# A change to a kernel

A Trainium2 kernel in Tile for eight cores. Each change is traced through the code before it is run; then its result is given, and at the end why.

## The inputs

From the reference program:

~~~python
kernel_name = 'mk_macaron_d2_jaxref_r4_25161d'
~~~

The reference program's inputs, by name, type and shape, before any split over the cores:

~~~text
L0_attn_x: bfloat16 [4, 512, 512]
L0_attn_qkv: bfloat16 [512, 1536]
L0_attn_o_proj: bfloat16 [512, 512]
L0_attn_gamma: bfloat16 [512]
L0_attn_beta: bfloat16 [512]
L0_ffn_W1: bfloat16 [2048, 512]
L0_ffn_W2: bfloat16 [512, 2048]
L0_ffn_W3: bfloat16 [2048, 512]
L1_attn_B: bfloat16 [256, 512]
L1_attn_C: bfloat16 [512, 256]
L1_attn_D: bfloat16 [512]
L1_ffn_gate_w: bfloat16 [1408, 512]
L1_ffn_up_w: bfloat16 [1408, 512]
L1_ffn_down_w: bfloat16 [512, 1408]
L1_ffn_gate_s: bfloat16 [1408]
L1_ffn_up_s: bfloat16 [1408]
L1_ffn_down_s: bfloat16 [512]
~~~

## The kernel

This version passes the check below. Lines that stand in the diff are not repeated here, as marked.

~~~python
import numpy as np
import ml_dtypes
import concourse.bass as bass
from concourse import mybir
from concourse.replica_groups import get_hbm_peer
BF = mybir.dt.bfloat16
F32 = mybir.dt.float32
ALU = mybir.AluOpType
ACT = mybir.ActivationFunctionType
AX = mybir.AxisListType
P = 128
D = 512
EPS = 1e-5
MASKED = -1e30
ALL = ("core_a", "core_b", "hbm")
GROUPS = [list(range(8))]
def input_shard_spec():
    return {
        "L0_attn_x": (("core_a", "core_b"), None, None),
        "L0_ffn_W1": (ALL, None),
        "L0_ffn_W2": (ALL, None),
        "L0_ffn_W3": (ALL, None),
        "L0_attn_o_proj": (None, "hbm"),
        "L1_attn_B": (ALL, None),
        "L1_attn_C": (ALL, None),
        "L1_ffn_gate_w": (ALL, None),
        "L1_ffn_up_w": (ALL, None),
        "L1_ffn_down_w": (ALL, None),
        "L1_ffn_gate_s": (ALL,),
        "L1_ffn_up_s": (ALL,),
        "L1_ffn_down_s": (ALL,),
    }
def _hadamard(n):
    h = np.ones((1, 1), np.float32)
    while h.shape[0] < n:
        h = np.block([[h, h], [h, -h]])
    return h
def _tables():
    ident = np.eye(P, dtype=np.float32)
    had = _hadamard(P)
    had16 = np.kron(np.eye(8, dtype=np.float32), _hadamard(16))
    const = np.concatenate([ident, had, had16], axis=1).astype(ml_dtypes.bfloat16)
    tri = np.where(np.arange(P)[None, :] <= np.arange(P)[:, None], 0.0, MASKED)
    zero = np.zeros((P, P))
    dead = np.full((P, P), MASKED)
    rows = []
    for h in range(2):
        rows.append(
            np.concatenate(
                [tri, zero if h else dead, zero, tri, zero, dead if h else zero], axis=1
            )
        )
    mask = np.concatenate(rows, axis=0).astype(ml_dtypes.bfloat16)
    return const, mask
def kernel(tc, ins, outs):
    nc = tc.nc
    out = outs[0]
    ins = {k: v[tuple(slice(None) for _ in v.shape)] for k, v in ins.items()}
    const_np, mask_np = _tables()
    const_d = nc.inline_tensor(const_np, name="k_const")
    mask_d = nc.inline_tensor(mask_np, name="k_mask")
    import contextlib
    with contextlib.ExitStack() as es:
        wp = es.enter_context(tc.sbuf_pool(name="wp", bufs=1))
        sp = es.enter_context(tc.sbuf_pool(name="sp", bufs=2))
# ... lines 66 to 72 stand in the diff
        nc.scalar.dma_start(out=w3n[:], in_=ins["L0_ffn_W3"].rearrange("(k p) d -> p k d", p=P))
        const = wp.tile([P, 3 * P], BF, name="const")
        nc.sync.dma_start(out=const[:], in_=const_d[:, :])
        ident = const[:, 0:P]
        had = const[:, P : 2 * P]
        had16 = const[:, 2 * P : 3 * P]
        w2n = wp.tile([P, 8, P], BF, name="w2n", tag="w2n")
        nc.sync.dma_start(
            out=w2n[:], in_=ins["L0_ffn_W2"].flatten().rearrange("(j p l) -> p j l", j=8, p=P)
        )
        pid_sc = nc.scalar.partition_id()
        h_sc = nc.scalar.snap(pid_sc % 2)
        x_in = ins["L0_attn_x"]
        xb = [wp.tile([P, D], BF, name=f"xb{t}") for t in range(2)]
        nc.scalar.dma_start(out=xb[0][:], in_=x_in[0, bass.ds(h_sc * P, P), :])
        nc.scalar.dma_start(out=xb[1][:], in_=x_in[0, bass.ds(384 - h_sc * P, P), :])
        half2 = wp.tile([P, 2], F32, name="half2")
        nc.gpsimd.memset(half2[:], -0.5)
        half = half2[:, 0:1]
        srow = wp.tile([16, P], BF, name="srow")
        nc.gpsimd.memset(srow[:], 0.0)
        m13 = [wp.tile([P, 1024], BF, name=f"m13_{k}", tag=f"m13_{k}") for k in range(2)]
        W13 = [wp.tile([P, 8, 2, 4, P], BF, name=f"W13_{k}") for k in range(2)]
        m2 = wp.tile([P, 16, 64], BF, name="m2")
        W2g = wp.tile([P, 8, 16, 64], BF, name="W2g")
        NI = 176
        mgu = wp.tile([P, 8, NI], BF, name="mgu")
        GU = wp.tile([P, 8, 8, NI], BF, name="GU")
        NM = 1472
        mm = wp.tile([P, NM], BF, name="mm")
        MM = wp.tile([P, 8, NM], BF, name="MM")
# ... lines 104 to 325 stand in the diff
        BTc = wp.tile([P, 4, 8, 32], BF, name="BTc", tag="wk")
# ... lines 327 to 393 stand in the diff
                    kvp[t][:], kv[t][:], remote_sem=cc.sems[5 + t], pid=peer.peer_pid,
                    routing_id=peer.peer_routing_id, dma_engine_mask=peer.peer_dma_mask,
# ... lines 396 to 425 stand in the diff
                    )
            sm = sp.tile([P, 4, P], F32, name="sm", tag="tmpf")
            nc.vector.tensor_tensor(
                out=sm[:, 0:nk, :], in0=sps[:, 0:nk, :],
                in1=mk.rearrange("p (a b) -> p a b", b=P), op=ALU.add,
            )
            nm = sp.tile([P, 1], F32, name="nm")
# ... lines 433 to 465 stand in the diff
                    nc.tensor.matmul(
                        pst[:, m, :], lhsT=BTf[:, k, m * P : (m + 1) * P], rhs=zT[:, k, :],
                        start=k == 0, stop=k == 3,
# ... lines 469 to 504 stand in the diff
~~~

## The check

Each version is built for the chip and then run in the instruction-level simulator with its race detector on. The run must end, and the outputs must be finite and agree with the reference within bounds. A version can fail by a data race, a semaphore race, a deadlock, NaN or inf, wrong values, a read of memory that it has not written, or a refusal by the build. The simulator fills memory that was never written with NaN and refuses most reads of bytes that still belong to an earlier tile. Tile gives a tile its slot at its first write; tiles of one tag take their slots in the order in which the code first writes them, while other ready work may be reordered; a deadlock over slots is found when the kernel is built.

## Change 1, to the kernel above

~~~diff
--- before.py
+++ after.py
@@ -66,7 +66,7 @@
         ps = es.enter_context(tc.psum_pool(name="ps", bufs=2))
         def psum(tag, shape, dt=F32):
             return ps.tile(shape, dt, name=f"ps_{tag}", tag=tag)
-        es.enter_context(tc.manual_schedule(engines={mybir.EngineType.Pool}))
+        es.enter_context(tc.manual_schedule())
         w1n = wp.tile([P, 2, D], BF, name="w1n", tag="w1n")
         nc.sync.dma_start(out=w1n[:], in_=ins["L0_ffn_W1"].rearrange("(k p) d -> p k d", p=P))
         w3n = wp.tile([P, 2, D], BF, name="w3n", tag="w3n")
@@ -104,222 +104,247 @@
         kvp = [wp.tile([P, 8, P], BF, name=f"kvp{t}") for t in range(2)]
         oall = [wp.tile([P, 8, D], BF, name=f"oall{t}") for t in range(2)]
         shared = [W13[0][:], W13[1][:], W2g[:], GU[:], MM[:]] + [w[:] for w in kvp + oall]
-        cc = es.enter_context(tc.collective(replica_groups=GROUPS, shared_outs=shared, sems=11))
+        cc = es.enter_context(tc.collective(replica_groups=GROUPS, shared_outs=shared, sems=12))
         flat = "R p f -> S p R f"
         def gather(i, dst, src, acq):
             inc = cc.remote_dma_broadcast_einops(dst, src, remote_sem=cc.sems[i], repeat=flat)
             cc.wait_inc(cc.sems[i], inc, acquire=[acq])
-        for hk in range(2):
-            pt = psum("tp", [P, 8, P], BF)
-            for w, src in enumerate((w1n, w3n)):
-                for dk in range(4):
-                    nc.tensor.transpose(
-                        pt[:, w * 4 + dk, :], src[:, hk, dk * P : (dk + 1) * P], ident
-                    )
-            nc.vector.tensor_copy(m13[hk][:, 0:512], pt[:, 0:4, :].rearrange("p a b -> p (a b)"))
-            nc.scalar.copy(m13[hk][:, 512:1024], pt[:, 4:8, :].rearrange("p a b -> p (a b)"))
-        gather(0, W13[0][:].rearrange("p r a b c -> p r (a b c)"), m13[0][:], W13[0][:])
-        def later(shape, name, tag=None):
-            w = wp.tile(shape, BF, name=name, tag=tag or name)
-            nc.gpsimd.memset(w[0:1, 0:1] if len(shape) == 2 else w[0:1, 0:1, 0:1], 0.0)
-            return w
-        def on_sync():
-            p = nc.sync.partition_id()
-            return nc.sync.snap(p % 2), nc.sync.snap(p // 2)
-        h_sp, dk_sp = on_sync()
         qkv = ins["L0_attn_qkv"]
-        wqv = later([P, 3 * D], "wqv")
+        wo = wp.tile([P, 4, 256], BF, name="wo")
+        nc.sync.dma_start(out=wo[:], in_=ins["L0_attn_o_proj"].rearrange("(k p) n -> p k n", p=P))
+        pid_sp = nc.sync.partition_id()
+        h_sp, dk_sp = nc.sync.snap(pid_sp % 2), nc.sync.snap(pid_sp // 2)
+        wqv = wp.tile([P, 3 * D], BF, name="wqv")
         nc.sync.dma_start(out=wqv[:], in_=qkv[bass.ds(dk_sp * P, P), :])
-        wk = later([P, 2, D], "wk")
+        wk = wp.tile([P, 2, D], BF, name="wk", tag="wk")
         nc.sync.dma_start(
             out=wk[:], in_=qkv[bass.ds(h_sp * 256, 256), D : 2 * D].rearrange("(k p) n -> p k n", p=P)
         )
-        wo = later([P, 4, 256], "wo")
-        nc.sync.dma_start(out=wo[:], in_=ins["L0_attn_o_proj"].rearrange("(k p) n -> p k n", p=P))
-        dnn = later([64, 1408], "dnn")
+        dnn = wp.tile([64, 1408], BF, name="dnn")
         nc.sync.dma_start(out=dnn[:], in_=ins["L1_ffn_down_w"][:, :])
-        bn_ = later([32, D], "bn_")
+        bn_ = wp.tile([32, D], BF, name="bn_")
         nc.sync.dma_start(out=bn_[:], in_=ins["L1_attn_B"][:, :])
-        cn_ = later([64, 256], "cn_")
+        cn_ = wp.tile([64, 256], BF, name="cn_")
         nc.sync.dma_start(out=cn_[:], in_=ins["L1_attn_C"][:, :])
         nc.sync.dma_start(out=srow[0:4, :], in_=ins["L0_attn_gamma"].rearrange("(k p) -> k p", p=P))
         nc.sync.dma_start(out=srow[4:8, :], in_=ins["L0_attn_beta"].rearrange("(k p) -> k p", p=P))
         nc.sync.dma_start(out=srow[12:13, 0:64], in_=ins["L1_ffn_down_s"].unsqueeze(0))
-        gun = later([P, 4, D], "gun")
         for w, nm in enumerate(("gate", "up")):
             ss = ins[f"L1_ffn_{nm}_s"].unsqueeze(0)
             nc.sync.dma_start(out=srow[8 + 2 * w : 9 + 2 * w, :], in_=ss[:, 0:P])
             nc.sync.dma_start(out=srow[9 + 2 * w : 10 + 2 * w, 0:48], in_=ss[:, P:NI])
-            src = ins[f"L1_ffn_{nm}_w"]
-            nc.sync.dma_start(out=gun[:, 2 * w, :], in_=src[0:P, :])
-            nc.sync.dma_start(out=gun[0:48, 2 * w + 1, :], in_=src[P:NI, :])
+        gun = wp.tile([P, 4, D], BF, name="gun")
         mask = wp.tile([P, 768], BF, name="mask")
-        nc.sync.dma_start(out=mask[:], in_=mask_d[bass.ds(h_sp * P, P), :])
         dvec = wp.tile([P, D], BF, name="dvec")
-        nc.sync.dma_start(out=dvec[:], in_=ins["L1_attn_D"].partition_broadcast(P))
-        gather(1, W13[1][:].rearrange("p r a b c -> p r (a b c)"), m13[1][:], W13[1][:])
-        def ln_stats(x):
-            st = sp.tile([P, 6], F32, name="st")
-            nc.vector.bn_stats(out=st[:], in_=x)
+        def late_loads():
+            for w in (gun[0:1, 0:1, 0:1], mask[0:1, 0:1], dvec[0:1, 0:1]):
+                nc.gpsimd.memset(w, 0.0)
+            nc.sync.dma_start(out=mask[:], in_=mask_d[bass.ds(h_sp * P, P), :])
+            for w, nm in enumerate(("gate", "up")):
+                src = ins[f"L1_ffn_{nm}_w"]
+                nc.sync.dma_start(out=gun[:, 2 * w, :], in_=src[0:P, :])
+                nc.sync.dma_start(out=gun[0:48, 2 * w + 1, :], in_=src[P:NI, :])
+            nc.sync.dma_start(out=dvec[:], in_=ins["L1_attn_D"].partition_broadcast(P))
+        def ln_start(x, attn=False, split=True):
+            st = sp.tile([P, 2, 6], F32, name="st")
+            for i in range(2):
+                nc.vector.bn_stats(out=st[:, i, :], in_=x[:, i * 256 : (i + 1) * 256])
             mv = sp.tile([P, 2], F32, name="mv")
             nc.vector.bn_aggr(out=mv[:], in_=st[:])
-            ve = sp.tile([P, 1], F32, name="ve")
+            ve = sp.tile([P, 2], F32, name="ve")
+            n = 1
+            if attn:
+                nc.vector.tensor_scalar(
+                    out=ve[:, 0:1], in0=mv[:, 1:2], scalar1=1.0 + EPS, scalar2=EPS * EPS, op0=ALU.mult, op1=ALU.add
+                )
+                n = 2
             nc.vector.tensor_scalar(
-                out=ve[:], in0=mv[:, 1:2], scalar1=EPS, scalar2=None, op0=ALU.add
-            )
-            r = sp.tile([P, 1], F32, name="r")
-            nc.gpsimd.tensor_tensor(out=r[:], in0=ve[:], in1=half, op=ALU.pow)
+                out=ve[:, n - 1 : n], in0=mv[:, 1:2], scalar1=EPS, scalar2=None, op0=ALU.add
+            )
+            r = sp.tile([P, 2], F32, name="r")
+            nc.gpsimd.tensor_tensor(out=r[:, 0:n], in0=ve[:, 0:n], in1=half2[:, 0:n], op=ALU.pow)
             return mv, r
         def normalize(x, mv, r):
             z = sp.tile([P, D], BF, name="z")
             nc.vector.tensor_scalar(
-                out=z[:], in0=x, scalar1=mv[:, 0:1], scalar2=r[:], op0=ALU.subtract, op1=ALU.mult
+                out=z[:], in0=x, scalar1=mv[:, 0:1], scalar2=r[:, 0:1], op0=ALU.subtract, op1=ALU.mult
             )
             return z
-        def transpose(z, dst, gb=None):
+        def transpose(z):
             pt = psum("tp", [P, 4, P], BF)
             for k in range(4):
                 nc.tensor.transpose(pt[:, k, :], z[:, k * P : (k + 1) * P], ident)
-            if gb is None:
-                nc.vector.tensor_copy(dst[:, 0:4, :], pt[:])
-            else:
-                for k in range(4):
-                    nc.vector.tensor_scalar(
-                        out=dst[:, k, :], in0=pt[:, k, :], scalar1=gb[0][:, k : k + 1],
-                        scalar2=gb[1][:, k : k + 1], op0=ALU.mult, op1=ALU.add,
-                    )
-        def ln_T(x, nm):
-            mv, r = ln_stats(x)
+            return pt
+        def ln_T(x, t, first=False):
+            yield 0, 0, 0
+            mv, r = ln_start(x)
+            yield 0, 0.9, 0
             z = normalize(x, mv, r)
-            zT = sp.tile([P, 4, P], BF, name=f"zT{nm}")
-            transpose(z, zT)
+            yield 0.3, 0.6, 0
+            pt = transpose(z)
+            zT = sp.tile([P, 4, P], BF, name=f"zT{t}")
+            nc.vector.tensor_copy(zT[:], pt[:])
             return z, zT
-        def up(zT, nchunk, lhs, t):
+        def up(zT, nchunk, lhs, t, nb=(0, 0)):
             hid = wp.tile([P, 16, P], BF, name=f"hid{t}", tag=f"hid{t}")
             c0 = 0
+            lat = 0.6
             while c0 < nchunk:
                 n = min(4, nchunk - c0)
-                g = psum("g", [P, 4, P])
-                u = psum("u", [P, 4, P])
-                for w, dst in enumerate((g, u)):
+                s = sp.tile([P, 4, P], BF, name="s")
+                for w in range(2):
+                    yield n * 0.265, lat, nb[c0 // 8]
+                    lat = 0
+                    dst = psum("gu"[w], [P, 4, P])
                     for j in range(n):
                         for k in range(4):
                             nc.tensor.matmul(
                                 dst[:, j, :], lhsT=lhs(c0 + j, w, k), rhs=zT[:, k, :],
                                 start=k == 0, stop=k == 3,
                             )
-                s = sp.tile([P, 4, P], BF, name="s")
-                nc.scalar.activation(s[:, 0:n, :], g[:, 0:n, :], ACT.Silu)
+                    if w == 0:
+                        nc.scalar.activation(s[:, 0:n, :], dst[:, 0:n, :], ACT.Silu)
                 nc.vector.tensor_tensor(
-                    out=hid[:, c0 : c0 + n, :], in0=s[:, 0:n, :], in1=u[:, 0:n, :], op=ALU.mult
+                    out=hid[:, c0 : c0 + n, :], in0=s[:, 0:n, :], in1=dst[:, 0:n, :], op=ALU.mult
                 )
                 c0 += n
             return hid
-        def down(hid, nchunk, rhs):
-            acc = psum("acc", [P, D])
-            for c in range(nchunk):
+        def ffn(x, zT, which, stage, t, nb=(0, 0, 0), last=False):
+            n = 16 if which == 0 else 11
+            lhs, rhs = (lhs0, rhs0) if which == 0 else (lhs1, rhs1)
+            hid = yield from up(zT, n, lhs, t, nb)
+            y = sp.tile([P, D], BF if last else F32, name=f"x{stage}_{t}", tag=f"xl{t}" if last else f"x{t}")
+            for h in range(2):
+                cols = slice(h * 256, (h + 1) * 256)
+                for c0 in range(0, n, 8):
+                    m = min(8, n - c0)
+                    yield m * 0.132, 0, nb[2]
+                    if c0 == 0:
+                        acc = psum("acc", [P, 256])
+                    for c in range(c0, c0 + m):
+                        nc.tensor.matmul(
+                            acc[:], lhsT=hid[:, c, :], rhs=rhs(c, h), start=c == 0, stop=c == n - 1
+                        )
+                nc.vector.tensor_tensor(out=y[:, cols], in0=acc[:], in1=x[:, cols], op=ALU.add)
+                if last:
+                    yield from store(y, t, h)
+            return y[:]
+        scal = wp.tile([P, 16], F32, name="scal")
+        gus = scal[:, 8:12].rearrange("p (w q) -> p w q", w=2)
+        dns = scal[0:64, 12:13]
+        def prep():
+            for hk in range(2):
+                yield 0.9, 0, 0
+                pt = psum("tp", [P, 8, P], BF)
+                for w, src in enumerate((w1n, w3n)):
+                    for dk in range(4):
+                        nc.tensor.transpose(
+                            pt[:, w * 4 + dk, :], src[:, hk, dk * P : (dk + 1) * P], ident
+                        )
+                nc.vector.tensor_copy(m13[hk][:, 0:512], pt[:, 0:4, :].rearrange("p a b -> p (a b)"))
+                nc.scalar.copy(m13[hk][:, 512:1024], pt[:, 4:8, :].rearrange("p a b -> p (a b)"))
+                gather(hk, W13[hk][:].rearrange("p r a b c -> p r (a b c)"), m13[hk][:], W13[hk][:])
+            yield 0.8, 0.3, 0
+            t1 = wp.tile([P, 8, P], BF, name="t1", tag="t1")
+            for hf in range(2):
+                pt = psum("acc", [P, 4, P])
+                for j in range(4):
+                    nc.tensor.matmul(
+                        pt[:, j, :], lhsT=w2n[:, hf * 4 + j, :], rhs=had16, start=True, stop=True
+                    )
+                (nc.vector.tensor_copy if hf else nc.scalar.copy)(t1[:, hf * 4 : hf * 4 + 4, :], pt[:])
+            yield 0.8, 0.7, 0
+            w2scale = 0.5 / float(np.sqrt(2048.0))
+            for hf in range(2):
+                pt = psum("acc", [P, 4, 8, 16])
                 nc.tensor.matmul(
-                    acc[:], lhsT=hid[:, c, :], rhs=rhs(c), start=c == 0, stop=c == nchunk - 1
-                )
-            return acc
-        zT0 = [ln_T(xb[t][:], t)[1] for t in range(2)]
-        t1 = wp.tile([P, 8, P], BF, name="t1", tag="t1")
-        for hf in range(2):
-            pt = psum("acc", [P, 4, P])
+                    pt[:].rearrange("p j d c -> p (j d c)"),
+                    lhsT=had,
+                    rhs=t1[:, hf * 4 : hf * 4 + 4, :].rearrange("p j k -> p (j k)"),
+                    start=True,
+                    stop=True,
+                )
+                dst = m2[:, :, hf * 32 : (hf + 1) * 32].rearrange("p c (j d) -> p j d c", j=4)
+                for j in range(4):
+                    if j % 2:
+                        nc.vector.tensor_scalar(
+                            out=dst[:, j], in0=pt[:, j], scalar1=w2scale, scalar2=None, op0=ALU.mult
+                        )
+                    else:
+                        nc.scalar.mul(dst[:, j], pt[:, j], w2scale)
+            gather(2, W2g[:].rearrange("p r c d -> p r (c d)"), m2[:].rearrange("p c d -> p (c d)"), W2g[:])
+            late_loads()
+            yield 1.5, 0.3, T_FOLD
+            fqv = wp.tile([P, 8, P], BF, name="fqv")
+            fk = wp.tile([P, 4, 2, P], BF, name="fk")
+            pt = psum("tp", [P, 8, P], BF)
+            for j in range(4):
+                nc.tensor.transpose(pt[:, j, :], wqv[:, j * P : (j + 1) * P], ident)
+                nc.tensor.transpose(pt[:, 4 + j, :], wqv[:, 2 * D + j * P : 2 * D + (j + 1) * P], ident)
+            nc.vector.tensor_copy(fqv[:], pt[:])
+            pt = psum("tp", [P, 4, 2, P], BF)
+            for j in range(4):
+                for e in range(2):
+                    nc.tensor.transpose(pt[:, j, e, :], wk[:, e, j * P : (j + 1) * P], ident)
+            nc.vector.tensor_copy(fk[:], pt[:])
+            yield 0.9, 0.7, 0
+            pt = psum("acc", [P, 2, 256])
             for j in range(4):
                 nc.tensor.matmul(
-                    pt[:, j, :], lhsT=w2n[:, hf * 4 + j, :], rhs=had16, start=True, stop=True
-                )
-            (nc.vector.tensor_copy if hf else nc.scalar.copy)(t1[:, hf * 4 : hf * 4 + 4, :], pt[:])
-        w2scale = 0.5 / float(np.sqrt(2048.0))
-        for hf in range(2):
-            pt = psum("acc", [P, 4, 8, 16])
-            nc.tensor.matmul(
-                pt[:].rearrange("p j d c -> p (j d c)"),
-                lhsT=had,
-                rhs=t1[:, hf * 4 : hf * 4 + 4, :].rearrange("p j k -> p (j k)"),
-                start=True,
-                stop=True,
-            )
-            dst = m2[:, :, hf * 32 : (hf + 1) * 32].rearrange("p c (j d) -> p j d c", j=4)
+                    pt[:, 0, :], lhsT=fqv[:, j, :], rhs=fk[:, j].rearrange("p e n -> p (e n)"),
+                    start=j == 0, stop=j == 3,
+                )
             for j in range(4):
-                if j % 2:
+                nc.tensor.matmul(pt[:, 1, :], lhsT=fqv[:, 4 + j, :], rhs=wo[:, j, :], start=j == 0, stop=j == 3)
+            nc.scalar.copy(mm[:, 960:NM], pt[:].rearrange("p a b -> p (a b)"))
+            yield 0.1, 0, T_DN
+            pt = psum("tp", [P, 16], BF)
+            nc.tensor.transpose(pt[:], srow[:], ident[0:16, 0:16])
+            nc.vector.tensor_copy(scal[:], pt[:])
+            yield 0.8, 1.0, 0
+            dsc = wp.tile([64, 1408], BF, name="dsc")
+            dview = dnn[:].rearrange("p (r i) -> p r i", r=8)
+            dns2 = wp.tile([64, 1], F32, name="dns2")
+            nc.vector.tensor_scalar(out=dns2[:], in0=dns, scalar1=0.5, scalar2=None, op0=ALU.mult)
+            nc.vector.tensor_scalar(
+                out=dsc[:, 0:1024].rearrange("p (r i) -> p r i", r=8), in0=dview[:, :, 0:P],
+                scalar1=dns2[:], scalar2=None, op0=ALU.mult,
+            )
+            nc.vector.tensor_scalar(
+                out=dsc[:, 1024:1408].rearrange("p (r i) -> p r i", r=8), in0=dview[:, :, P:NI],
+                scalar1=dns2[:], scalar2=None, op0=ALU.mult,
+            )
+            pt = psum("tp", [P, 11, 64], BF)
+            for k in range(11):
+                nc.tensor.transpose(pt[:, k, :], dsc[:, k * P : (k + 1) * P], ident[0:64, 0:64])
+            nc.vector.tensor_copy(mm[:, 0:704], pt[:].rearrange("p a b -> p (a b)"))
+            pt = psum("tp", [P, 256], BF)
+            for k in range(4):
+                nc.tensor.transpose(
+                    pt[:, k * 32 : (k + 1) * 32], bn_[:, k * P : (k + 1) * P], ident[0:32, 0:32]
+                )
+            for k in range(2):
+                nc.tensor.transpose(
+                    pt[:, 128 + k * 64 : 192 + k * 64], cn_[:, k * P : (k + 1) * P], ident[0:64, 0:64]
+                )
+            nc.vector.tensor_copy(mm[:, 704:960], pt[:])
+            gather(3, MM[:], mm[:], MM[:])
+            for w in range(2):
+                for q, n in ((0, P), (1, 48)):
+                    yield 0.25, 0.3, T_GU
+                    ws = sp.tile([P, D], BF, name="ws", tag="qT")
                     nc.vector.tensor_scalar(
-                        out=dst[:, j], in0=pt[:, j], scalar1=w2scale, scalar2=None, op0=ALU.mult
-                    )
-                else:
-                    nc.scalar.mul(dst[:, j], pt[:, j], w2scale)
-        gather(2, W2g[:].rearrange("p r c d -> p r (c d)"), m2[:].rearrange("p c d -> p (c d)"), W2g[:])
-        fqv = wp.tile([P, 8, P], BF, name="fqv")
-        fk = wp.tile([P, 4, 2, P], BF, name="fk")
-        pt = psum("tp", [P, 8, P], BF)
-        for j in range(4):
-            nc.tensor.transpose(pt[:, j, :], wqv[:, j * P : (j + 1) * P], ident)
-            nc.tensor.transpose(pt[:, 4 + j, :], wqv[:, 2 * D + j * P : 2 * D + (j + 1) * P], ident)
-        nc.vector.tensor_copy(fqv[:], pt[:])
-        pt = psum("tp", [P, 4, 2, P], BF)
-        for j in range(4):
-            for e in range(2):
-                nc.tensor.transpose(pt[:, j, e, :], wk[:, e, j * P : (j + 1) * P], ident)
-        nc.vector.tensor_copy(fk[:], pt[:])
-        pt = psum("acc", [P, 2, 256])
-        for j in range(4):
-            nc.tensor.matmul(
-                pt[:, 0, :], lhsT=fqv[:, j, :], rhs=fk[:, j].rearrange("p e n -> p (e n)"),
-                start=j == 0, stop=j == 3,
-            )
-        for j in range(4):
-            nc.tensor.matmul(pt[:, 1, :], lhsT=fqv[:, 4 + j, :], rhs=wo[:, j, :], start=j == 0, stop=j == 3)
-        nc.scalar.copy(mm[:, 960:NM], pt[:].rearrange("p a b -> p (a b)"))
-        scal = wp.tile([P, 16], F32, name="scal")
-        pt = psum("tp", [P, 16], BF)
-        nc.tensor.transpose(pt[:], srow[:], ident[0:16, 0:16])
-        nc.vector.tensor_copy(scal[:], pt[:])
-        gbf = scal
-        gus = scal[:, 8:12].rearrange("p (w q) -> p w q", w=2)
-        dns = scal[0:64, 12:13]
-        dsc = wp.tile([64, 1408], BF, name="dsc")
-        dview = dnn[:].rearrange("p (r i) -> p r i", r=8)
-        dns2 = wp.tile([64, 1], F32, name="dns2")
-        nc.vector.tensor_scalar(out=dns2[:], in0=dns, scalar1=0.5, scalar2=None, op0=ALU.mult)
-        nc.vector.tensor_scalar(
-            out=dsc[:, 0:1024].rearrange("p (r i) -> p r i", r=8), in0=dview[:, :, 0:P],
-            scalar1=dns2[:], scalar2=None, op0=ALU.mult,
-        )
-        nc.vector.tensor_scalar(
-            out=dsc[:, 1024:1408].rearrange("p (r i) -> p r i", r=8), in0=dview[:, :, P:NI],
-            scalar1=dns2[:], scalar2=None, op0=ALU.mult,
-        )
-        pt = psum("tp", [P, 11, 64], BF)
-        for k in range(11):
-            nc.tensor.transpose(pt[:, k, :], dsc[:, k * P : (k + 1) * P], ident[0:64, 0:64])
-        nc.vector.tensor_copy(mm[:, 0:704], pt[:].rearrange("p a b -> p (a b)"))
-        pt = psum("tp", [P, 256], BF)
-        for k in range(4):
-            nc.tensor.transpose(
-                pt[:, k * 32 : (k + 1) * 32], bn_[:, k * P : (k + 1) * P], ident[0:32, 0:32]
-            )
-        for k in range(2):
-            nc.tensor.transpose(
-                pt[:, 128 + k * 64 : 192 + k * 64], cn_[:, k * P : (k + 1) * P], ident[0:64, 0:64]
-            )
-        nc.vector.tensor_copy(mm[:, 704:960], pt[:])
-        gather(3, MM[:], mm[:], MM[:])
-        for w in range(2):
-            for q, n in ((0, P), (1, 48)):
-                ws = sp.tile([P, D], BF, name="ws", tag="s")
-                nc.vector.tensor_scalar(
-                    out=ws[0:n], in0=gun[0:n, 2 * w + q, :], scalar1=gus[0:n, w, q : q + 1], scalar2=None,
-                    op0=ALU.mult,
-                )
-                pt = psum("tp", [P, 4, P], BF)
-                for dk in range(4):
-                    nc.tensor.transpose(
-                        pt[:, dk, 0:n], ws[0:n, dk * P : (dk + 1) * P], ident[0:n, 0:n]
-                    )
-                (nc.vector.tensor_copy if q else nc.scalar.copy)(
-                    mgu[:, 4 * w : 4 * w + 4, q * P : q * P + n], pt[:, :, 0:n]
-                )
+                        out=ws[0:n], in0=gun[0:n, 2 * w + q, :], scalar1=gus[0:n, w, q : q + 1], scalar2=None,
+                        op0=ALU.mult,
+                    )
+                    pt = psum("tp", [P, 4, P], BF)
+                    for dk in range(4):
+                        nc.tensor.transpose(
+                            pt[:, dk, 0:n], ws[0:n, dk * P : (dk + 1) * P], ident[0:n, 0:n]
+                        )
+                    (nc.vector.tensor_copy if q else nc.scalar.copy)(
+                        mgu[:, 4 * w : 4 * w + 4, q * P : q * P + n], pt[:, :, 0:n]
+                    )
         DN = MM[:, :, 0:704].rearrange("p r (k d) -> p k r d", k=11)
         BT = MM[:, :, 704:832].rearrange("p r (k n) -> p k r n", k=4)
         CT = MM[:, :, 832:960].rearrange("p r (k d) -> p k r d", k=2)
@@ -327,67 +352,22 @@
         BTf = BTc[:].rearrange("p k r n -> p k (r n)")
         GT = wp.tile([P, 8, 8, 48], BF, name="GT")
         GTf = GT[:].rearrange("p k r i -> p k (r i)")
-        def regroup():
-            nc.vector.tensor_copy(BTc[:], BT)
-            for w in range(8):
-                nc.vector.tensor_copy(GT[:, w], GU[:, :, w, P:NI])
         def a_lhs(k, m):
             return MM[:, 2 * k + m // 2, 960 + (m % 2) * P : 1088 + (m % 2) * P]
         def m_rhs(k):
             return MM[:, 2 * k : 2 * k + 2, 1216:NM]
         def lhs0(c, w, k):
             return W13[c // 8][:, c % 8, w, k, :]
-        def rhs0(c):
-            return W2g[:, :, 2 * (c % 8) + c // 8, :]
+        def rhs0(c, h):
+            return W2g[:, 4 * h : 4 * h + 4, 2 * (c % 8) + c // 8, :]
         def lhs1(c, w, k):
             if c < 8:
                 return GU[:, c, 4 * w + k, 0:P]
             return GTf[:, 4 * w + k, (c - 8) * P : (c - 7) * P]
-        def rhs1(c):
-            return DN[:, c]
-        def ffn(x, z_T, which, stage, t, last=False):
-            n = 16 if which == 0 else 11
-            lhs, rhs = (lhs0, rhs0) if which == 0 else (lhs1, rhs1)
-            hid = up(z_T, n, lhs, t)
-            acc = down(hid, n, rhs)
-            y = sp.tile([P, D], BF if last else F32, name=f"x{stage}_{t}", tag=f"xl{t}" if last else f"x{t}")
-            nc.vector.tensor_tensor(out=y[:], in0=acc[:], in1=x, op=ALU.add)
-            return y[:]
+        def rhs1(c, h):
+            return DN[:, c, 4 * h : 4 * h + 4]
         kv = [wp.tile([P, 8, P], BF, name=f"kv{t}", tag=("w2n", "t1")[t]) for t in range(2)]
-        eps2 = EPS * EPS
-        def attn_prep(x, t):
-            st = sp.tile([P, 6], F32, name="st")
-            nc.vector.bn_stats(out=st[:], in_=x)
-            mv = sp.tile([P, 2], F32, name="mv")
-            nc.vector.bn_aggr(out=mv[:], in_=st[:])
-            ve = sp.tile([P, 2], F32, name="ve2")
-            nc.vector.tensor_scalar(
-                out=ve[:, 0:1], in0=mv[:, 1:2], scalar1=1.0 + EPS, scalar2=eps2, op0=ALU.mult, op1=ALU.add
-            )
-            nc.vector.tensor_scalar(
-                out=ve[:, 1:2], in0=mv[:, 1:2], scalar1=EPS, scalar2=None, op0=ALU.add
-            )
-            r = sp.tile([P, 2], F32, name="r2")
-            nc.gpsimd.tensor_tensor(out=r[:], in0=ve[:], in1=half2[:], op=ALU.pow)
-            z = normalize(x, mv, r[:, 0:1])
-            pt = psum("tp", [P, 4, P], BF)
-            for k in range(4):
-                nc.tensor.transpose(pt[:, k, :], z[:, k * P : (k + 1) * P], ident)
-            for k in range(4):
-                if k % 2:
-                    nc.scalar.activation(
-                        kv[t][:, k, :], pt[:, k, :], ACT.Identity, bias=gbf[:, 4 + k : 5 + k],
-                        scale=gbf[:, k : k + 1],
-                    )
-                else:
-                    nc.vector.tensor_scalar(
-                        out=kv[t][:, k, :], in0=pt[:, k, :], scalar1=gbf[:, k : k + 1],
-                        scalar2=gbf[:, 4 + k : 5 + k], op0=ALU.mult, op1=ALU.add,
-                    )
-            pv = psum("u", [P, D])
-            for k in range(4):
-                nc.tensor.matmul(pv[:], lhsT=kv[t][:, k, :], rhs=m_rhs(k), start=k == 0, stop=k == 3)
-            nc.vector.tensor_copy(kv[t][:, 4:8, :].rearrange("p a b -> p (a b)"), pv[:])
+        def send_kv(t):
             for arm in tc.SwitchCoreId([mybir.EngineType.Pool], n=128):
                 peer = get_hbm_peer(arm.pa)
                 cc.remote_dma(
@@ -396,30 +376,56 @@
                     local_sem=cc.sems[9 + t],
                 )
                 cc.wait_inc(cc.sems[9 + t], 16, acquire_for_writing=[kv[t][:]], block_collective=True)
-            if t == 0:
-                gather(4, GU[:].rearrange("p r k i -> p r (k i)"), mgu[:].rearrange("p k i -> p (k i)"), GU[:])
+            cc.wait_inc(cc.sems[5 + t], 16, acquire=[kvp[t][:]], expected_ns=2500)
+        def attn(x, t):
+            yield 0, 0, 0
+            mv, r = ln_start(x, attn=True)
+            yield 0, 0.9, 0
+            z = normalize(x, mv, r)
+            yield 0.3, 0.6, T_MM
+            pt = transpose(z)
+            for k in range(4):
+                if k % 2:
+                    nc.scalar.activation(
+                        kv[t][:, k, :], pt[:, k, :], ACT.Identity, bias=scal[:, 4 + k : 5 + k],
+                        scale=scal[:, k : k + 1],
+                    )
+                else:
+                    nc.vector.tensor_scalar(
+                        out=kv[t][:, k, :], in0=pt[:, k, :], scalar1=scal[:, k : k + 1],
+                        scalar2=scal[:, 4 + k : 5 + k], op0=ALU.mult, op1=ALU.add,
+                    )
+            yield 1.05, 0.8, 0
+            pv = psum("u", [P, D])
+            for k in range(4):
+                nc.tensor.matmul(pv[:], lhsT=kv[t][:, k, :], rhs=m_rhs(k), start=k == 0, stop=k == 3)
+            nc.scalar.copy(kv[t][:, 4:8, :].rearrange("p a b -> p (a b)"), pv[:])
+            send_kv(t)
+            yield 1.05, 0, 0
             pq = psum("g", [P, 4, P])
             for m in range(4):
                 for k in range(4):
                     nc.tensor.matmul(
                         pq[:, m, :], lhsT=a_lhs(k, m), rhs=kv[t][:, k, :], start=k == 0, stop=k == 3
                     )
-            q = sp.tile([P, 4, P], BF, name=f"qT{t}")
-            nc.scalar.mul(q[:], pq[:], 1.0 / float(np.sqrt(512.0)))
+            q = sp.tile([P, 4, P], BF, name="qT")
+            nc.vector.tensor_scalar(
+                out=q[:], in0=pq[:], scalar1=1.0 / float(np.sqrt(512.0)), scalar2=None, op0=ALU.mult
+            )
             z1 = sp.tile([P, D], F32, name="z1", tag="tmpf")
             nc.vector.tensor_scalar(
                 out=z1[:], in0=x, scalar1=mv[:, 0:1], scalar2=r[:, 1:2], op0=ALU.subtract, op1=ALU.mult
             )
             xz = wp.tile([P, D], F32, name=f"xz{t}", tag=("w1n", "w3n")[t])
             nc.gpsimd.tensor_tensor(out=xz[:], in0=x, in1=z1[:], op=ALU.add)
-            return q, xz
-        def attn(q, xz, t):
-            cc.wait_inc(cc.sems[5 + t], 16, acquire=[kvp[t][:]], expected_ns=2500)
+            if t == 0:
+                gather(4, GU[:].rearrange("p r k i -> p r (k i)"), mgu[:].rearrange("p k i -> p (k i)"), GU[:])
             keys = [kv[0], kvp[0]] if t == 0 else [kv[0], kv[1], kvp[0], kvp[1]]
             nk = len(keys)
             mk = mask[:, 0:256] if t == 0 else mask[:, 256:768]
             sps = psum("u", [P, 4, P])
             for i, kt in enumerate(keys):
+                yield 0.27, (0.7 if i == 0 else 0.9 if i == nk // 2 else 0), 0
                 for k in range(4):
                     nc.tensor.matmul(
                         sps[:, i, :], lhsT=q[:, k, :], rhs=kt[:, k, :], start=k == 0, stop=k == 3
@@ -433,33 +439,42 @@
             nc.vector.reduce_max(
                 out=nm[:], in_=sm[:, 0:nk, :].rearrange("p a b -> p (a b)"), axis=AX.X, negate=True
             )
+            yield 0, 1.3, 0
             pr = sp.tile([P, 4, P], BF, name="pr")
             rsum = sp.tile([P, 1], F32, name="rsum")
             nc.scalar.activation(pr[:, 0:nk, :], sm[:, 0:nk, :], ACT.Exp, bias=nm[:], accum_out=rsum[:])
-            rinv = sp.tile([P, 1], F32, name="rinv")
-            nc.vector.reciprocal(out=rinv[:], in_=rsum[:])
+            yield nk * 0.07, 0.8, 0
             ppt = psum("tp", [P, 4, P], BF)
             for i in range(nk):
                 nc.tensor.transpose(ppt[:, i, :], pr[:, i, :], ident)
             prT = sp.tile([P, 4, P], BF, name="prT")
             nc.vector.tensor_copy(prT[:, 0:nk, :], ppt[:, 0:nk, :])
-            acc = psum("acc", [P, D])
-            for i, kt in enumerate(keys):
-                nc.tensor.matmul(
-                    acc[:], lhsT=prT[:, i, :], rhs=kt[:, 4:8, :].rearrange("p a b -> p (a b)"),
-                    start=i == 0, stop=i == nk - 1,
-                )
+            rinv = sp.tile([P, 1], F32, name="rinv")
+            nc.vector.reciprocal(out=rinv[:], in_=rsum[:])
             y = sp.tile([P, D], F32, name=f"x2_{t}", tag=f"x{t}")
-            nc.vector.scalar_tensor_tensor(
-                out=y[:], in0=acc[:], scalar=rinv[:], in1=xz[:], op0=ALU.mult, op1=ALU.add
-            )
+            lat = 0.6
+            for h in range(2):
+                cols = slice(h * 256, (h + 1) * 256)
+                yield nk * 0.13, lat, 0
+                lat = 0
+                acc = psum("acc", [P, 256])
+                for i, kt in enumerate(keys):
+                    nc.tensor.matmul(
+                        acc[:], lhsT=prT[:, i, :],
+                        rhs=kt[:, 4 + 2 * h : 6 + 2 * h, :].rearrange("p a b -> p (a b)"),
+                        start=i == 0, stop=i == nk - 1,
+                    )
+                nc.vector.scalar_tensor_tensor(
+                    out=y[:, cols], in0=acc[:], scalar=rinv[:], in1=xz[:, cols], op0=ALU.mult, op1=ALU.add
+                )
             return y[:]
         def ssm(x, t):
-            z, zT = ln_T(x, t)
+            z, zT = yield from ln_T(x, t)
             dz = sp.tile([P, D], F32, name="dz", tag="tmpf")
             nc.gpsimd.tensor_tensor(out=dz[:], in0=z[:], in1=dvec[:], op=ALU.mult)
             xd = wp.tile([P, D], F32, name="xd", tag=("w1n", "w3n")[t])
             nc.gpsimd.tensor_tensor(out=xd[:], in0=dz[:], in1=x, op=ALU.add)
+            yield 0.53, 0.6, 0
             pst = psum("g", [P, 4, P])
             for m in range(2):
                 for k in range(4):
@@ -469,36 +484,75 @@
                     )
             stt = sp.tile([P, 2, P], BF, name="stt")
             nc.scalar.activation(stt[:], pst[:, 0:2, :], ACT.Tanh)
-            acc = psum("acc", [P, D])
-            for m in range(2):
-                nc.tensor.matmul(acc[:], lhsT=stt[:, m, :], rhs=CT[:, m], start=m == 0, stop=m == 1)
             y = sp.tile([P, D], F32, name=f"x5_{t}", tag=f"x{t}")
-            nc.vector.tensor_tensor(out=y[:], in0=acc[:], in1=xd[:], op=ALU.add)
+            lat = 0.5
+            for h in range(2):
+                cols = slice(h * 256, (h + 1) * 256)
+                yield 0.27, lat, 0
+                lat = 0
+                acc = psum("acc", [P, 256])
+                for m in range(2):
+                    nc.tensor.matmul(
+                        acc[:], lhsT=stt[:, m, :], rhs=CT[:, m, 4 * h : 4 * h + 4], start=m == 0, stop=m == 1
+                    )
+                nc.vector.tensor_tensor(out=y[:, cols], in0=acc[:], in1=xd[:, cols], op=ALU.add)
             return y[:]
-        def store(x, t):
-            inc = cc.remote_dma_broadcast_einops(oall[t][:], x, remote_sem=cc.sems[7 + t], repeat=flat)
-            cc.wait_inc(cc.sems[7 + t], inc, acquire=[oall[t][:]])
-            for h in range(2):
-                row = h * P if t == 0 else 384 - h * P
-                nc.sync.dma_start(
-                    out=out[:, row : row + P, :].rearrange("b p d -> p b d"),
-                    in_=oall[t][:].rearrange("p (b h) d -> p h b d", h=2)[:, h],
-                )
-        x = [xb[0][:], xb[1][:]]
-        zT = list(zT0)
-        for t in range(2):
-            x[t] = ffn(x[t], zT[t], 0, 1, t)
-            q, xz = attn_prep(x[t], t)
-            x[t] = attn(q, xz, t)
-            zT[t] = ln_T(x[t], t)[1]
-        regroup()
-        for t in range(2):
-            x[t] = ffn(x[t], zT[t], 0, 3, t)
-            zT[t] = ln_T(x[t], t)[1]
-        for t in range(2):
-            x[t] = ffn(x[t], zT[t], 1, 4, t)
-            x[t] = ssm(x[t], t)
-            zT[t] = ln_T(x[t], t)[1]
-        for t in range(2):
-            x[t] = ffn(x[t], zT[t], 1, 6, t, last=True)
-            store(x[t], t)
+        def store(y, t, h):
+            yield 0, 0, 0
+            if t == 0 and h == 0:
+                return
+            if t == 0:
+                inc = cc.remote_dma_broadcast_einops(oall[t][:], y[:], remote_sem=cc.sems[7], repeat=flat)
+                cc.wait_inc(cc.sems[7], inc, acquire=[oall[t][:]])
+                parts = [(0, 512)]
+            else:
+                cols = slice(h * 256, (h + 1) * 256)
+                dst = oall[t][:, :, cols]
+                sem = cc.sems[8 if h == 0 else 11]
+                inc = cc.remote_dma_broadcast_einops(dst, y[:, cols], remote_sem=sem, repeat=flat)
+                cc.wait_inc(sem, inc, acquire=[dst])
+                parts = [(h * 256, 256)]
+            for c, n in parts:
+                for hh in range(2):
+                    row = hh * P if t == 0 else 384 - hh * P
+                    nc.sync.dma_start(
+                        out=out[:, row : row + P, c : c + n].rearrange("b p d -> p b d"),
+                        in_=oall[t][:, :, c : c + n].rearrange("p (b h) d -> p h b d", h=2)[:, hh],
+                    )
+        LEAD, STICK = 8.0, 4.0
+        T_H = (21.0, 27.0)
+        T_W2, T_FOLD, T_DN, T_MM, T_GU = 33.0, 17.0, 19.0, 41.0, 30.0
+        def regroup():
+            nc.vector.tensor_copy(BTc[:], BT)
+            for w in range(8):
+                nc.vector.tensor_copy(GT[:, w], GU[:, :, w, P:NI])
+        def stream(t):
+            x = xb[t][:]
+            yield 0, 0, 16.0
+            _, zT = yield from ln_T(x, t)
+            x = yield from ffn(x, zT, 0, 1, t, nb=T_H + (T_W2,))
+            x = yield from attn(x, t)
+            _, zT = yield from ln_T(x, t)
+            x = yield from ffn(x, zT, 0, 3, t)
+            if t == 0:
+                regroup()
+            _, zT = yield from ln_T(x, t)
+            x = yield from ffn(x, zT, 1, 4, t)
+            x = yield from ssm(x, t)
+            _, zT = yield from ln_T(x, t)
+            yield from ffn(x, zT, 1, 6, t, last=True)
+        now, last = 12.5, None
+        live = [[g, next(g), now, -lead, i] for i, (g, lead) in enumerate(((prep(), 1e3), (stream(0), LEAD), (stream(1), 0.0)))]
+        while live:
+            now = max(now, min(max(w[2] + w[1][1], w[1][2]) for w in live))
+            ready = [w for w in live if max(w[2] + w[1][1], w[1][2]) <= now]
+            w = min(ready, key=lambda w: (w[1][0] > 0.9, w[3] - (STICK if w[4] == last else 0.0), w[4]))
+            now += w[1][0]
+            w[2] = now
+            w[3] += w[1][0]
+            if w[1][0] > 0.5:
+                last = w[4]
+            try:
+                w[1] = next(w[0])
+            except StopIteration:
+                live.remove(w)
~~~

### Trace

1. The diff in order.
   - `manual_schedule()` drops its Pool-only argument, so every engine issues in code order.
   - `sems=12` adds index 11.
   - `later()` and its memsets go; the weight loads sit earlier in the code. `gun`, `mask` and `dvec` move to `late_loads()`.
   - `ln_start` uses two `bn_stats` into `st[P,2,6]`, and `ve`/`r` become `[P,2]`.
   - Preparation becomes the generator `prep()`, the two row tiles become `stream(0)` and `stream(1)`, and a Python loop interleaves them.
   - Down, attention and ssm accumulators become `[P,256]` halves. `ws` and `q` share tag `qT`.
   - `send_kv` now also waits on `sems[5 + t]`, and `gather(4)` moves behind it.
   - `store` for t=1 sends two column halves on sems 8 and 11.

2. Names. `prep()` uses `T_FOLD`, `late_loads` and `gather`; `attn` uses `T_MM`; `ffn` uses `lhs0` and `store`. Every generator body starts only at `next(g)` in the `live` line, below all these definitions, so each closure resolves.

3. Emission order: does any stream emit a read before its writer? The loop is run from `now` = 12.5.
   - Prep: 13.4 (m13[0], gather 0), 14.3 (gather 1), 15.4 (t1).
   - Both streams open at 16.0 and emit `ln_start`. Prep reaches 16.9: m2, gather 2 and `late_loads`.
   - Prep folds at 18.7, mm is written at 20.3, `scal` at 20.4.
   - Stream 0 starts `up` at 21.0 and ends its first step at 22.06. Prep's 0.8 step then precedes the 1.06 steps: 22.86, gather 3.
   - The four `ws` steps open at 30 and end near 34.

   Stream 0's down needs 33 (W2g, sent at 16.9). Its attention transposes need 41, when `scal`, MM and mgu are all written. W13[1] is read from 27. These reads follow their writers.

4. Stream 1 depends on stream 0: `keys` for t=1 names `kv[0]` and `kvp[0]`. Near 41, stream 0 has priority about 5.0 and stream 1 about 6. `STICK` keeps stream 1 running to about 9, then stream 0 emits `pv` and `send_kv(0)`. Stream 1 must reach about 13 before its attention, with `pv` and `pq` still ahead of its scores. Stream 0's write and acquire come first.

5. `regroup()` runs only `if t == 0`, yet stream 1 reads `GTf` and `BTf`. Could it get there first? Stream 0 reaches `regroup` at about 5.3 + 3.3 + 0.3 + 12.7 = 21.6. Stream 1 enters stage 4 at about 13 + 4.8 + 0.3 + 12.7 = 30.8, and reads GTf about 4 later. Stream 1 leads by `STICK` = 4 plus what fits into stream 0's latencies, of which stream 0's third stage has almost none, plus its own steps of at most 0.9, which precede the 1.06 steps. The gap of 9 holds. GU itself is gathered in stream 0's attention, earlier.

6. Slots under in-order issue: a third live tile of a two-slot tag could wait on an instruction issued later on the same engine.
   - `acc`: ffn keeps one across its chunk yield (chunks 0–7, then 8–15), so at most two live. Prep's `acc` uses end at 20.3, before 33.
   - `u`: `sps` stays live over the `keys` yields, one per stream; `pv` and the up tile are consumed in their own step.
   - `g`, `tp`: each is consumed in the step that fills it.
   - `s`: live between w=0 and w=1, one per stream. `tmpf`: `z1` is read by Pool's add before `sm` of that stream exists; `sm` lives over one yield. `mv`, `r`, `z`, `pr`, `prT`, `rsum`, `rinv`: one per stream.
   - `qT`: `ws` ends near 34, and `q` starts after 41.

   Two streams against two slots fits everywhere, given slots taken from the free pool.

7. Single-slot tags: `kv[1]` is created before `t1` under tag `t1`. The slot goes at first write, and t1 is written near 15.4 while kv[1] is written after 41. Likewise w2n then kv[0], w1n/w3n then xz then xd, and wk then BTc: each earlier tile's last reader is already emitted. `hid{t}` is rewritten only after that stream's own down matmuls.

8. PSUM. Four tags of two bank-sized slots make eight banks. The Trainium skill's PSUM page says `first_mm` clears bits over the whole bank and quadrants written. Does an open group lose bits across a yield? Each `acc` has a bank to itself, with `start=c == 0` once. In `sps` and the fold, one column group stops before the next starts, so clearing its bits does not alter its data.

9. Shapes. `rhs0` gives `[P,4,64]`, 256 columns for `acc` of 256. `rhs1` and `CT` give 4×64. `kt[:, 4+2h:6+2h, :]` gives 2×128. Both halves cover 0:512 of `y`, and output chunks of 256 follow r-major order, as the full read did. `bn_aggr` over two equal 256-element groups yields the same mean and variance. `r[:, 0:1]` and `r[:, 1:2]` keep the two attention meanings. Pool's pow touches SBUF only.

10. Loads. `late_loads` memsets one element of each tile before the DMA; `mask` columns are fully loaded, and `gun[0:48, 2w+1]` matches `ws[0:48]`. `srow` is zeroed before its row loads. The other tiles are filled by their DMA before any transpose. SBUF shrinks: two `qT{t}` tags become one, and `ve2`/`r2` vanish.

11. Pool order across cores: `send_kv` sends, waits sem 9+t, then sem 5+t, and only then `xz` and gather 4. Can two cores hold each other? Every core emits the same sequence, and the send precedes the wait for the peer. The pows feeding kv[t] are earlier on Pool. No cycle forms.

12. Final store. For t=1, half 0 uses sem 8 and half 1 sem 11, each with one broadcast and one wait. Index 11 fits `sems=12`. A fast core may write columns 256:512 while another stores 0:256: the bytes are disjoint and each acquire names its own slice. `y[:, 0:256]` is sent while VectorE writes 256:512, again disjoint. Whether the einops helper takes the strided `dst` rests on its unprinted body; the pattern `S p R f` names the same axes.

13. Forecast. The riskiest new access is stream 1's read of `GTf`/`BTf`, closed by `LEAD = 8.0` with the extra attention work of stream 1. Next is the slot count, closed by one live tile per stream. No printed line fails; the residue is the strided half broadcast. A pass is expected.

Verdict before the run: it passes the check (chance of passing: 77 in 100).

### Result

The version passed the check.

## Why change 1 passed

A near version deadlocked:

~~~text
concourse.bass_interp.DeadlockException: Deadlock detected!
Tile ws_483 (needed by I-484, InstTensorScalarPtr from kernel.py::336) is waiting for a slot of tag 's' of pool 'sp' (bufs=2); all of that tag's slots are held by s_296, s_465.
If the tiles on a line above must be live at the same time, raise bufs= for their tag or give some of them another tag.
Core 0, ins I-486, InstMatmult from kernel.py::342 deadlocked waiting for instruction I-484, InstTensorScalarPtr from kernel.py::336 to complete in instruction I-486
Core 0, ins I-487, InstMatmult from kernel.py::342 deadlocked waiting for instruction I-484, InstTensorScalarPtr from kernel.py::336 to complete in instruction I-487
[cut]
~~~

From that version to this one (the hunks that bear on the fault; 4 others are left out):

~~~diff
--- before.py
+++ after.py
@@ -192,10 +192,9 @@
             while c0 < nchunk:
                 n = min(4, nchunk - c0)
-                g = psum("g", [P, 4, P])
-                u = psum("u", [P, 4, P])
                 s = sp.tile([P, 4, P], BF, name="s")
-                for w, dst in enumerate((g, u)):
+                for w in range(2):
                     yield n * 0.265, lat, nb[c0 // 8]
                     lat = 0
+                    dst = psum("gu"[w], [P, 4, P])
                     for j in range(n):
                         for k in range(4):
@@ -218,8 +217,9 @@
             for h in range(2):
                 cols = slice(h * 256, (h + 1) * 256)
-                acc = psum("acc", [P, 256])
                 for c0 in range(0, n, 8):
                     m = min(8, n - c0)
                     yield m * 0.132, 0, nb[2]
+                    if c0 == 0:
+                        acc = psum("acc", [P, 256])
                     for c in range(c0, c0 + m):
                         nc.tensor.matmul(
~~~

The riskiest place was the two-slot tag `s`. In `up`, `s` is first written by the Silu at `w == 0` and last read by the multiply after `w == 1`, with a `yield` between. Each stream can therefore hold one slot while `prep` emits.

Recounting the loop: stream 1 takes one step, ending at about 27.1. Stream 0 ends its `c0 = 12`, `w == 0` step at about 30.28. `prep` then emits the first `ws`, past `T_GU` = 30, so both `s` tiles are live.

The near version had `ws` under tag `s`. That line is not printed, but the message says so: `ws_483` waits for a slot of `s`, held by `s_296` and `s_465`. The matmults I-486 and I-487 wait for I-484, the scaling of `ws`. The multiplies that would free the two `s` tiles are VectorE instructions that the loop emits after I-484. With `manual_schedule()` VectorE issues in code order, so they stand behind the very instruction that waits; this half comes from the code, not from the message.

`tag="qT"` closes it. The two printed hunks only move `psum` calls past a `yield`, and a slot is given at the first write, so they change nothing for `s`. Each `ws` is used up within its own step, the last at about 34.5, and `q` is first written after `T_MM` = 41.

The kernel before the change also had `tag="s"`. There the whole `ws` loop stood before the first `up`, whose `s` was consumed in the same trip. The rule comes from the message and the code.

On a chip. No chip run of this version is shown, and a pass in the simulator leaves that open.

The trace in hindsight. The forecast was right. Step 6 decided it: one live `s` per stream, and "`ws` ends near 34, and `q` starts after 41". It did not count what tag `s` would have held had `ws` stayed there.

One step is false. Step 11: "waits sem 9+t, then sem 5+t, and only then `xz`". Only the wait on `cc.sems[9 + t]` has `block_collective=True` and runs on Pool. The one on `cc.sems[5 + t]` executes nothing; it holds later accesses of `kvp[t]`, not `xz` or gather 4. The lack of a cycle still stands.

The clock values of step 3 recount correctly, and the work totals of steps 4 and 5 do so to within one unit (stream 1 runs to about 9.8 before `pv`). Step 12 rested on the unprinted broadcast helper; the pass settles the strided half destination in the simulator only.

To carry over. When code streams are interleaved by hand under an in-order schedule, count for each tag the tiles held across a yield, and add any tile that a third stream writes under the same tag at that moment.
